# A change to a kernel

A Trainium2 kernel in raw Bass. Each change is traced through the code before it is run; then its result is given, and at the end why.

## The inputs

From the reference program:

~~~python
kernel_name = 'mk_prb_d1_jaxref_r8_0d6f52'
_drawn_inputs = setup_inputs
def setup_inputs(seed: int=0):
    np.random.seed(seed)
    _w = jnp.asarray
    def _L0_attn_setup():
        import jax, jax.numpy as jnp
        import numpy as np
        DIM_IN, DIM_K, DIM_V, N_QUERY = (128, 128, 128, 8)
        def _kaiming_uniform(key, shape):
            fan_in = shape[-2] if len(shape) > 1 else shape[-1]
            gain = 1.0 / np.sqrt(3.0)
            bound = gain * np.sqrt(3.0 / fan_in)
            return jax.random.uniform(key, shape, jnp.float32, -bound, bound)
        key = jax.random.key(seed)
        kx, kq, kk, kv, ko = jax.random.split(key, 5)
        x = jax.random.normal(kx, (4, 256, DIM_IN), dtype=jnp.float32)
        proj_q = _kaiming_uniform(kq, (N_QUERY, DIM_IN, DIM_K))
        proj_k = _kaiming_uniform(kk, (DIM_IN, DIM_K))
        proj_v = _kaiming_uniform(kv, (DIM_IN, DIM_V))
        proj_o = _kaiming_uniform(ko, (N_QUERY, DIM_IN, DIM_V))
        return {'x': x, 'proj_q': proj_q, 'proj_k': proj_k, 'proj_v': proj_v, 'proj_o': proj_o}
    _L0_attn_in = _L0_attn_setup()
    def _L0_ffn_setup():
        import jax, jax.numpy as jnp
        import numpy as np
        A, M, H = (4, 128, 128)
        E, N = (8, 512)
        key = jax.random.key(seed)
        kx, k1, k2 = jax.random.split(key, 3)
        x = jax.random.normal(kx, (A, M, H), dtype=jnp.float32)
        w1 = jax.random.normal(k1, (E, H, N), dtype=jnp.float32) * 0.02
        w2 = jax.random.normal(k2, (E, N, H), dtype=jnp.float32) * 0.02
        return {'x': x, 'w1': w1, 'w2': w2}
    _L0_ffn_in = _L0_ffn_setup()
    _d = {'L0_attn_x': _L0_attn_in['x'], 'L0_attn_proj_q': _L0_attn_in['proj_q'], 'L0_attn_proj_k': _L0_attn_in['proj_k'], 'L0_attn_proj_v': _L0_attn_in['proj_v'], 'L0_attn_proj_o': _L0_attn_in['proj_o'], 'L0_ffn_w1': _L0_ffn_in['w1'], 'L0_ffn_w2': _L0_ffn_in['w2']}
    _x0 = _d['L0_attn_x']
    _d['L0_attn_x'] = jax.random.normal(jax.random.fold_in(jax.random.key(seed), 1), (8, 1024, 128), dtype=_x0.dtype)
    del _x0
    return _d
def setup_inputs(seed=0):
    import zlib
    import numpy as np
    out = dict(_drawn_inputs(seed))
    spreads = {}
    factors = {}
    for name, (base, spread) in spreads.items():
        noise = np.random.default_rng([zlib.crc32(name.encode()), seed]).standard_normal(out[name].shape)
        drawn = base * np.exp(spread * noise) if base else spread * noise
        out[name] = jnp.asarray(drawn.astype(out[name].dtype))
    for name, factor in factors.items():
        out[name] = (out[name] * factor).astype(out[name].dtype)
    return out
~~~

## The kernel

This version passes the check below. Parts that the changes do not touch are left out, as marked.

~~~python
import math
import concourse.bass as bass
from concourse import mybir
from contextlib import ExitStack
F32, F16, U32 = mybir.dt.float32, mybir.dt.float16, mybir.dt.uint32
ALU = mybir.AluOpType
ACT = mybir.ActivationFunctionType
AX_X, AX_XY = mybir.AxisListType.X, mybir.AxisListType.XY
P = 128
EPS = 1e-5
TINY = 2.0 ** -100
EXPONENT = 0x7F800000
LOG_BOOST = math.log(16.0)
def attention_ffn(nc, x, wq, wk, wv, wo, w1, w2, out):
    B, N, D = x.shape
    H = wq.shape[0]
    E, _, M = w1.shape
    assert D == P and N == 1024 and H == 8 and M == 512
    NT = N // P
    HT = NT // 2
    TILES = B * NT
    PAIRS = B * H
    BLOCKS = 2 * PAIRS
    UNITS = 4 * BLOCKS
    PERIODS = UNITS + 9
    MC = M // P
    YW = P + 2
    BANK = 512
    SB = 6
    PR = 4
    RING = 12
    KEEP = 3 * NT
    AHEAD = NT + 2
    FIRST_TILES = ((0, HT), (HT, HT), (NT, AHEAD - NT))
    x_tiles = x.rearrange("b (t p) d -> p (b t) d", p=P)
    out_tiles = out.rearrange("b (t p) d -> p (b t) d", p=P)
    ctx = ExitStack()
    with ctx:
        def sb(name, shape, dt):
            return ctx.enter_context(nc.sbuf_tensor(name, shape, dt))
        def pb(name, shape, dt=F32):
            return ctx.enter_context(nc.psum_tensor(name, shape, dt))
        def sem(name):
            return ctx.enter_context(nc.semaphore(name))
        xacc = sb("xacc", [P, TILES, D], F32)
        xn_hi = sb("xn_hi", [P, KEEP, D], F16)
        xn_lo = sb("xn_lo", [P, KEEP, D], F16)
# ... lines 48 to 66 left out
        scale = sb("scale", [P, 3], F32)
# ... lines 68 to 72 left out
        g_lo = sb("g_lo", [P, 2, BANK], F16)
        key_max = sb("key_max", [P, 2, P], F16)
        minus_max = sb("minus_max", [P, 2, P], F16)
        pr32 = sb("pr32", [P, PR, N], F32)
        pr_hi = sb("pr_hi", [P, RING, N], F16)
        pr_lo = sb("pr_lo", [P, RING, N], F16)
        t_hi = sb("t_hi", [P, BANK], F16)
        t_lo = sb("t_lo", [P, BANK], F16)
        recip = sb("recip", [P, 2, 2], F32)
        y_tmp = sb("y_tmp", [P, 2, 2, D], F32)
        ffn_tmp = sb("ffn_tmp", [P, D], F32)
        w1_sb = sb("w1_sb", [P, E, M], F32)
        w2_sb = sb("w2_sb", [P, E, MC, D], F32)
        w1T = sb("w1T", [P, E, M], F32)
        wkv = sb("wkv", [P, 2, P], F32)
        wkvT = sb("wkvT", [P, 2 * P], F32)
        wq_first = sb("wq_first", [P, H], F32)
        boost = sb("boost", [P, 1], F32)
        wq_sb = pr32[:, 0, :].rearrange("p (h k) -> p h k", h=H)
# ... lines 92 to 107 left out
            sem(n) for n in ("ln_stats", "ln_mean", "ln_var", "ln_rstd", "ln_xn32", "ln_hi", "xn_ready"))
        xT_ps, xT_ready = sem("xT_ps"), sem("xT_ready")
        g_ps, g_hi_ready, g_lo_ready = sem("g_ps"), sem("g_hi_ready"), sem("g_lo_ready")
        high_done, keys_max, turned, max_found, rowed, bias_ready = (
            sem(n) for n in ("high_done", "keys_max", "turned", "max_found", "rowed", "bias_ready"))
        scores_ready, exp_done, p_hi_ready, p_lo_ready = (
            sem(n) for n in ("scores_ready", "exp_done", "p_hi_ready", "p_lo_ready"))
        pv_done, t_hi_ready, t_lo_ready = sem("pv_done"), sem("t_hi_ready"), sem("t_lo_ready")
        y_ps, y_recip, y_scaled, y_added = sem("y_ps"), sem("y_recip"), sem("y_scaled"), sem("y_added")
        ffn_ps, ffn_scaled, ffn_added = sem("ffn_ps"), sem("ffn_scaled"), sem("ffn_added")
        w1_turned, w1_evacuated, f_ps, f_copied = (
            sem(n) for n in ("w1_turned", "w1_evacuated", "f_ps", "f_copied"))
        stored = sem("stored")
        block = ctx.enter_context(nc.Block())
        def x_hi(tile, count=1):
            return xT[:, 0, (tile % KEEP) * P:(tile % KEEP + count) * P]
        def x_lo(tile, count=1):
            return xT[:, 1, (tile % KEEP) * P:(tile % KEEP + count) * P]
        def batch_tile(k):
            return (k // (2 * H)) * NT
        def query_tile(k):
            return batch_tile(k) + (k % 2) * HT
        def head(k):
            return (k // 2) % H
        def bank(u, half):
            at = (2 * u + half) % SB
            return s_ps[:, at * BANK:(at + 1) * BANK]
        def both_banks(u):
            at = (2 * u) % SB
            return s_ps[:, at * BANK:(at + 2) * BANK]
        a_ps = s_ps[:, 4 * BANK:6 * BANK]
        def c_ps(half):
            return s_ps[:, (2 + half) * BANK:(3 + half) * BANK]
        def first_turned(first):
            return (t_ps[:, BANK:2 * BANK] if first == 0 else s_ps[:, 3 * BANK:4 * BANK]).bitcast(F16)
        def summing(n):
            return (n + 1) // 4 - 2
        def sum_bank(k):
            return t_ps[:, (k % 2) * BANK:(k % 2 + 1) * BANK]
        W1_BANK, FOLD_BANK = 0, 1
        FOLDS = {4: 0, 5: 1}
        def turn_bank(n):
            return sum_bank(FOLD_BANK) if n < 4 else sum_bank(summing(n) + 1)
        def maxima_turned(u):
            if u % 4 == 2:
                return bank(u + 1, 1)[:, 0:P // 2].bitcast(F16)
            return turn_bank(u)[:, 0:P // 2].bitcast(F16)
        def maxima_row(u):
            return turn_bank(u + 1)[:, 2 * P:3 * P]
        def ffn_tile(n):
            pair, at = divmod(n, 8)
            late = pair - (PAIRS - NT)
            if at == 4:
                tile = pair - 2 if late < 0 else PAIRS - NT - 1 + 2 * late
            elif at == 0 and late >= 0:
                tile = PAIRS - NT - 2 + 2 * late
            else:
                return None
            return tile if 0 <= tile < TILES else None
        def turn_tile(n):
            pair, at = divmod(n, 8)
            if n == 4:
                return NT
            return pair + NT if at == 0 and pair >= 1 and pair + NT < TILES else None
        def ln_slot(tile):
            return AHEAD + tile % 2
        def ln_tile(pair):
            return pair + AHEAD if 0 <= pair and pair + AHEAD < TILES else None
        def projected(k):
            return bank(4 * (k - 1) + 2, 1) if k >= 1 else sum_bank(0)
        def head_part(k, g):
            return bank(4 * k + 12 + g, 1)
        SPREAD = {5: 1, 9: 2}
        def amax_row(n):
            return bank(0, 0)[0:1, 0:P] if n is None else bank(n + 1, 0)[0:1, 0:P]
        def amax_spread_ps(n):
            return bank(0, 1)[:, 0:1] if n is None else bank(n + 2, 0)[:, 0:1]
        def ffn_part(n):
            return bank(n + 1, 0)[:, 0:D]
        F_CENTRED = 7
        def turned_part(n):
            return bank(n + 1, 0)[:, 0:P].bitcast(F16)
        @block.sync
        def _(sp):
            sp.dma_start(wkv[:, 0, :], wk).then_inc(kv_in, 16)
            sp.dma_start(wkv[:, 1, :], wv).then_inc(kv_in, 16)
            sp.dma_start(xacc[:, 0:HT, :], x_tiles[:, 0:HT, :]).then_inc(x_in[0], 16)
            sp.dma_start(xacc[:, HT:NT, :], x_tiles[:, HT:NT, :]).then_inc(x_in[1], 16)
            sp.dma_start(wo_sb, wo.rearrange("h d v -> d h v")).then_inc(o_in, 16)
            sp.dma_start(xacc[:, NT:AHEAD, :], x_tiles[:, NT:AHEAD, :]).then_inc(x_in[2], 16)
            sp.dma_start(w1_sb[:, :, :], w1.rearrange("e h n -> h e n")).then_inc(w1_in, 16)
            sp.dma_start(xacc[:, AHEAD:2 * NT, :], x_tiles[:, AHEAD:2 * NT, :]).then_inc(x_in[3], 16)
            sp.dma_start(w2_sb[:, :, :, :], w2.rearrange("e (c p) d -> p e c d", p=P)).then_inc(w2_in, 16)
            sp.dma_start(xacc[:, 2 * NT:TILES, :], x_tiles[:, 2 * NT:TILES, :]).then_inc(x_in[4], 16)
            for b in range(B):
                for half in range(2):
                    k = 2 * (b * H + H - 1) + half
                    first = query_tile(k)
                    sp.wait_ge(ffn_added, first + HT)
                    sp.wait_ge(y_added, 2 * k + 2)
                    sp.dma_start(out_tiles[:, first:first + HT, :], xacc[:, first:first + HT, :]).then_inc(stored, 16)
            sp.wait_ge(stored, 16 * 2 * B)
        @block.gpsimd
        def _(pool):
            pool.memset(ident[:, :], 0.0).then_inc(consts, 1)
            pool.memset(minus_half[:, :], -0.5).then_inc(consts, 1)
            pool.wait_ge(consts, 1)
            pool.affine_select(out=ident[:, :], in_=ident[:, :], compare_op=ALU.not_equal, fill=1.0,
                               base=0, pattern=[[-1, P]], channel_multiplier=1).then_inc(consts, 1)
            pool.wait_ge(consts, 3)
            pool.tensor_copy(centre[:, :], ident[:, :]).then_inc(consts, 1)
# ... lines 219 to 222 left out
            def first_rstd(g):
                first, count = FIRST_TILES[g]
                pool.wait_ge(ln_var, g + 1)
                pool.tensor_tensor(rstd[:, first:first + count], var_eps[:, first:first + count],
                                   minus_half[:, 0:count], ALU.pow).then_inc(ln_rstd, count)
            def xn_low(tile, row, tiles):
                pool.wait_ge(ln_hi, tile + tiles)
                if tile:
                    pool.wait_ge(xn_ready, tile)
                at = tile % KEEP
                pool.tensor_tensor(xn_lo[:, at:at + tiles, 1:D], xn32[:, row:row + tiles, 1:D],
                                   xn_hi[:, at:at + tiles, 1:D], ALU.subtract).then_inc(xn_ready, tiles)
            first_rstd(0)
            first_rstd(1)
# ... lines 237 to 239 left out
            def normalise_next(tile):
                pool.wait_ge(ln_rstd, tile + 1)
                pool.wait_ge(ln_hi, tile)
                pool.wait_ge(xn_ready, tile)
                slot = ln_slot(tile)
                pool.tensor_scalar(xn32[:, 0, 1:D], xacc[:, tile, 1:D], mean_var[:, slot, 0:1],
                                   rstd[:, slot:slot + 1], ALU.subtract, ALU.mult).then_inc(ln_xn32, 1)
            def p_low(u):
                pool.wait_ge(p_hi_ready, u + 1)
                pool.tensor_tensor(pr_lo[:, u % RING, :], pr32[:, u % PR, :], pr_hi[:, u % RING, :], ALU.subtract)\
                    .then_inc(p_lo_ready, 1)
            def add_head(k, g, ffn_adds):
                tile = query_tile(k) + 2 * g
                acc = xacc[:, tile:tile + 2, :]
                if ffn_adds >= 1:
                    pool.wait_ge(ffn_added, ffn_adds)
                if k >= 1 or g >= 1:
                    pool.wait_ge(y_added, 2 * k + g)
                pool.wait_ge(y_scaled, 2 * k + g + 1)
                pool.tensor_tensor(acc, acc, y_tmp[:, g, :, :], ALU.add).then_inc(y_added, 1)
            def add_ffn(tile, head_adds):
                acc = xacc[:, tile, :]
                pool.wait_ge(y_added, head_adds)
                pool.wait_ge(ffn_scaled, tile + 1)
                pool.tensor_tensor(acc, acc, ffn_tmp[:, :], ALU.add).then_inc(ffn_added, 1)
            head_adds = ffn_adds = 0
            for n in range(PERIODS + 1):
                k, at = divmod(n, 4)
                if n == 2:
                    xn_low(NT, NT, AHEAD - NT)
                if 1 <= n < UNITS:
                    p_low(n - 1)
                if at == 0 and 0 <= k - 3 < BLOCKS:
                    add_head(k - 3, 0, ffn_adds)
                    head_adds += 1
                if (tile := ffn_tile(n)) is not None:
# ... lines 276 to 281 left out
                    if n % 8 == 0:
                        slot = ln_slot(tile)
                        pool.wait_ge(ln_var, tile - AHEAD + len(FIRST_TILES) + 1)
                        pool.tensor_tensor(rstd[:, slot:slot + 1], var_eps[:, slot:slot + 1], minus_half[:, 0:1], ALU.pow)\
                            .then_inc(ln_rstd, 1)
                    if n % 8 == 1:
                        normalise_next(tile)
                    if n % 8 == 4:
                        xn_low(tile, 0, 1)
        @block.scalar
        def _(act):
            act.dma_start(wq_sb, wq.rearrange("h d k -> d h k")).then_inc(q_in, 16)
            act.wait_ge(consts, 3)
            act.activation(ident16[:, :], ident[:, :], ACT.Copy).then_inc(consts, 1)
            def split_high(tile, row, tiles):
                act.wait_ge(ln_xn32, tile + tiles)
                if tile > NT:
                    act.wait_ge(ln_hi, tile)
                at = tile % KEEP
                act.activation(xn_hi[:, at:at + tiles, 1:D], xn32[:, row:row + tiles, 1:D], ACT.Copy)\
                   .then_inc(ln_hi, tiles)
            def empty_w1(e):
                act.wait_ge(w1_turned, e + 1)
                act.activation(w1T[:, e, :], sum_bank(W1_BANK), ACT.Copy).then_inc(w1_evacuated, 1)
            def high_of_a(first, count):
                heads = a_ps.rearrange("p (h k) -> p h k", h=H)[:, first:first + count, :]
                act.activation(a_hi[:, first:first + count, :], heads, ACT.Copy, scale=inv_scale[:, 0:1])\
                   .then_inc(hi_ready, 1)
            def empty_c(half):
                act.wait_ge(folded, half + 2)
                act.activation(c32[:, half * BANK:(half + 1) * BANK], c_ps(half), ACT.Copy).then_inc(c_copied, 1)
            split_high(0, 0, HT)
            split_high(HT, HT, HT)
            act.wait_ge(transposed, 3)
            act.activation(woT, s_ps[:, N:2 * N], ACT.Copy).then_inc(evacuated, 1)
            act.wait_ge(scales, 1)
            high_of_a(0, 1)
            def g_high(k):
                act.wait_ge(g_ps, k + 1)
                act.activation(g_hi[:, k % 2, :], projected(k), ACT.Copy).then_inc(g_hi_ready, 1)
            def exponentials(u):
                act.wait_ge(scores_ready, u + 1)
                if u >= PR:
                    act.wait_ge(p_lo_ready, u - PR + 1)
                act.activation(pr32[:, u % PR, :], both_banks(u), ACT.Exp, bias=boost[:, 0:1], scale=scale[:, 0:1])\
                   .then_inc(exp_done, 1)
            def p_high(u):
                act.wait_ge(exp_done, u + 1)
                if u >= RING:
                    act.wait_ge(pv_done, (u - RING) // 4 + 1)
                act.activation(pr_hi[:, u % RING, :], pr32[:, u % PR, :], ACT.Copy).then_inc(p_hi_ready, 1)
            def t_high(k):
                act.wait_ge(pv_done, k + 1)
                if k >= 1:
                    act.wait_ge(y_ps, 2 * k)
                act.activation(t_hi[:, :], sum_bank(k), ACT.Copy).then_inc(t_hi_ready, 1)
            g_high(0)
            empty_c(0)
            high_of_a(1, H - 1)
            empty_c(1)
            for n in range(PERIODS):
                k, at = divmod(n, 4)
                if n < 4:
                    empty_w1(2 * n)
                if at == 1 and k + 1 < BLOCKS:
                    g_high(k + 1)
                if at == 2 and 0 <= k - 2 < BLOCKS:
                    t_high(k - 2)
                if 1 <= n <= UNITS:
                    exponentials(n - 1)
                if at == 2 and 2 <= n <= UNITS + 1:
                    p_high(n - 2)
                if at != 1 and 1 <= n <= UNITS:
                    p_high(n - 1)
                if n % 8 == 4 and (tile := ln_tile(n // 8 - 1)) is not None:
                    split_high(tile, 0, 1)
                if n == 7:
                    act.wait_ge(scales, 2)
                    act.activation(c_hi[:, :, 0:P], c32[:, :].rearrange("p (h k) -> p h k", h=H), ACT.Copy,
                                   scale=inv_scale[:, 1:2]).then_inc(hi_ready, 1)
        @block.tensor
        def _(pe):
            def three_pass(dst, lhs_hi, lhs_lo, rhs_hi, rhs_lo, start=True, stop=True):
                pe.matmul(dst, lhs_hi, rhs_hi, start=start, stop=False)
                pe.matmul(dst, lhs_hi, rhs_lo, start=False, stop=False)
                return pe.matmul(dst, lhs_lo, rhs_hi, start=False, stop=stop)
            def keep_going(count):
                for n in range(count):
                    pe.matmul(sum_bank(0).rearrange("p (n c) -> p n c", c=P), ident16[:, :],
                              ident16[:, :].unsqueeze(1).to_broadcast([P, 4, P]), start=True, stop=True)
# ... lines 372 to 374 left out
            for n in range(2):
                last = pe.matmul(t_ps[:, n * P:(n + 1) * P], wkv[:, n, :], centre[:, :], start=True, stop=True)
            last.then_inc(transposed, 1)
            pe.wait_ge(q_in, 16)
            for h in range(H):
                last = pe.transpose(s_ps[:, h * P:(h + 1) * P], wq_sb[:, h, :], ident[:, :])
            last.then_inc(transposed, 1)
            pe.wait_ge(kv_ready, 1)
            keep_going(5)
            pe.wait_ge(evacuated, 1)
            for h in range(H):
                last = pe.matmul(a_ps[:, h * P:(h + 1) * P], wqT[:, h, :], wkvT[:, 0:P], start=True, stop=True)
            last.then_inc(folded, 1)
            pe.wait_ge(o_in, 16)
            for h in range(H):
                last = pe.transpose(s_ps[:, N + h * P:N + (h + 1) * P], wo_sb[:, h, :], ident[:, :])
            last.then_inc(transposed, 1)
            def fold_c(half):
                pe.wait_ge(evacuated, 2)
                if half == 1:
                    pe.wait_ge(xT_ready, NT)
                pe.matmul(c_ps(half), wkvT[:, P:2 * P], woT[:, half * BANK:(half + 1) * BANK], start=True, stop=True)\
                  .then_inc(folded, 1)
            def turn_tiles(first):
                pe.wait_ge(xn_ready, first + HT)
                if first:
                    pe.wait_ge(evacuated, 2)
                for t in range(first, first + HT):
                    at = (t - first) * 2 * P
                    pe.transpose(first_turned(first)[:, at:at + P], xn_hi[:, t, :], ident16[:, :])
                    last = pe.transpose(first_turned(first)[:, at + P:at + 2 * P], xn_lo[:, t, :], ident16[:, :])
                last.then_inc(xT_ps, 1)
            def row_of_amax(weight, n):
                pe.wait_ge(amax_ready, weight + 1)
                pe.matmul(amax_row(n), amax[:, weight:weight + 1], ident[:, :], start=True, stop=True)\
                  .then_inc(amax_rowed, 1)
            def spread_amax(weight, n):
                pe.wait_ge(amax_found, weight + 1)
                pe.matmul(amax_spread_ps(n), ones_row[0:1, :], amax_one[0:1, weight:weight + 1], start=True, stop=True)\
                  .then_inc(amax_spread, 1)
            def turn_w1(e):
                if e == 0:
                    pe.wait_ge(w1_in, 16)
                    pe.wait_ge(g_lo_ready, 1)
                else:
                    pe.wait_ge(w1_evacuated, e)
                for c in range(MC):
                    last = pe.transpose(sum_bank(W1_BANK)[:, c * P:(c + 1) * P], w1_sb[:, e, c * P:(c + 1) * P], ident[:, :])
                last.then_inc(w1_turned, 1)
            def project(k):
                tile = query_tile(k)
                pe.wait_ge(xT_ready, tile + HT)
                three_pass(projected(k), a_hi[:, head(k), :], a_lo[:, head(k), :], x_hi(tile, HT), x_lo(tile, HT))\
                    .then_inc(g_ps, 1)
            def high_pass(u, half):
                k, j = divmod(u, 4)
                if half == 0:
                    if j == 0:
                        pe.wait_ge(g_hi_ready, k + 1)
                        pe.wait_ge(xT_ready, batch_tile(k) + NT)
                    if (tile := ffn_tile(u - 1)) is not None:
                        pe.wait_ge(ffn_scaled, tile + 1)
                    if (tile := turn_tile(u - 1)) is not None:
                        pe.wait_ge(xT_ready, tile + 1)
                    if u >= 3:
                        pe.wait_ge(exp_done, u - 2)
                    if u == 1:
                        pe.wait_ge(c_copied, 1)
                    if u == F_CENTRED + 1:
                        pe.wait_ge(f_copied, 2)
                    if u - 1 in SPREAD:
                        pe.wait_ge(amax_found, SPREAD[u - 1] + 1)
                    if u - 2 in SPREAD:
                        pe.wait_ge(scales, SPREAD[u - 2] + 1)
                else:
                    if j == 2 and k + 1 < BLOCKS:
                        pe.wait_ge(g_lo_ready, k + 2)
                    if j == 0 and k >= 3:
                        pe.wait_ge(y_scaled, 2 * (k - 3) + 1)
                    if j == 1 and k >= 3:
                        pe.wait_ge(y_scaled, 2 * (k - 3) + 2)
                    if j == 3:
                        pe.wait_ge(max_found, u)
                    if u == 1:
                        pe.wait_ge(c_copied, 2)
                dst = bank(u, half)
                keys = batch_tile(k) + half * HT
                for i in range(HT):
                    last = pe.matmul(dst[:, i * P:(i + 1) * P], x_hi(keys + i), g_hi[:, k % 2, j * P:(j + 1) * P],
                                     start=i == 0, stop=False, skip_group_check=True)
                if half == 1:
                    last.then_inc(high_done, 1)
            def low_passes(u):
# ... lines 468 to 471 left out
                for t in range(NT):
# ... lines 473 to 475 left out
                    last = pe.matmul(dst, x_lo(batch_tile(k) + t), g_hi[:, k % 2, j * P:(j + 1) * P],
                                     start=False, stop=True, skip_group_check=True)
                last.then_inc(scores_ready, 1)
            def turn_keys_max(u):
                pe.wait_ge(keys_max, u + 1)
                if u >= 1:
                    pe.wait_ge(bias_ready, u)
                if u == 7:
                    pe.wait_ge(f_copied, 1)
                if u == 4:
                    pe.wait_ge(w1_evacuated, E)
                pe.transpose(maxima_turned(u), key_max[:, u % 2, :], ident16[:, :]).then_inc(turned, 1)
            def max_to_row(u):
                pe.wait_ge(max_found, u + 1)
                if u == 3:
                    pe.wait_ge(w1_evacuated, E)
                if u % 4 == 2 and summing(u) >= 0:
                    pe.wait_ge(t_lo_ready, summing(u) + 1)
                pe.matmul(maxima_row(u), minus_max[:, u % 2, :], ident16[:, :], start=True, stop=True)\
                  .then_inc(rowed, 1)
            def weigh(k, t, first, rest):
                tile = (batch_tile(k) + t) % KEEP
                at = (4 * k) % RING
                p_hi, p_lo = pr_hi[:, at:at + 4, t * P:(t + 1) * P], pr_lo[:, at:at + 4, t * P:(t + 1) * P]
                dst = sum_bank(k).rearrange("p (j c) -> p j c", j=4)
                if first:
                    if t == 0:
                        pe.wait_ge(p_lo_ready, 4 * k + 4)
                        if k >= 2:
                            pe.wait_ge(t_lo_ready, k - 1)
                        pe.wait_ge(bias_ready, min(4 * k + 6, UNITS))
                        if k == 1:
                            pe.wait_ge(f_copied, 1)
                    pe.matmul(dst, xn_hi[:, tile, :], p_hi, start=t == 0, stop=False)
                if rest:
                    pe.matmul(dst, xn_hi[:, tile, :], p_lo, start=False, stop=False)
                    done = pe.matmul(dst, xn_lo[:, tile, :], p_hi, start=False, stop=t == NT - 1)
                    if t == NT - 1:
                        done.then_inc(pv_done, 1)
            def fold_ffn(e):
                if e == 0:
                    pe.wait_ge(w2_in, 16)
                    pe.wait_ge(w1_evacuated, E)
                    pe.wait_ge(max_found, 4)
                    pe.wait_ge(bias_ready, 3)
                for c in range(MC):
                    last = pe.matmul(sum_bank(FOLD_BANK)[:, 0:D], w1T[:, e, c * P:(c + 1) * P], w2_sb[:, e, c, :],
                                     start=e == 0 and c == 0, stop=e == E - 1 and c == MC - 1)
                if e == E - 1:
                    last.then_inc(f_ps, 1)
            def chunk(n, place, first=True, rest=True):
                if n < 4 and rest:
                    turn_w1(2 * n + place)
                if n in FOLDS and rest:
                    for e in range(2):
                        fold_ffn(4 * FOLDS[n] + 2 * place + e)
                k, t = summing(n), 2 * ((n + 1) % 4) + 1 + place
                if t == NT:
                    k, t = k + 1, 0
                if 0 <= k < BLOCKS:
                    weigh(k, t, first, rest)
            def head_out(k, g):
                c_h, c_l = c_hi[:, head(k), :], c_lo[:, head(k), :]
                dst = head_part(k, g)
                for q in range(2):
                    cols = slice((2 * g + q) * P, (2 * g + q + 1) * P)
                    last = three_pass(dst[:, q * 256:q * 256 + YW], t_hi[:, cols], t_lo[:, cols], c_h, c_l)
                last.then_inc(y_ps, 1)
            def small_products(n):
                k, at = divmod(n, 4)
# ... lines 546 to 558 left out
                if at == 3 and 0 <= k - 2 < BLOCKS:
                    if k == 2:
                        pe.wait_ge(weights_ready, 3)
                    pe.wait_ge(t_lo_ready, k - 1)
                    if k >= 3:
                        pe.wait_ge(y_scaled, 2 * (k - 2))
                    head_out(k - 2, 0)
                if (tile := ffn_tile(n)) is not None:
                    pe.wait_ge(weights_ready, 4)
                    three_pass(ffn_part(n), x_hi(tile), x_lo(tile), f_hi[:, :], f_lo[:, :]).then_inc(ffn_ps, 1)
                if (tile := turn_tile(n)) is not None:
                    pe.wait_ge(xn_ready, tile + 1)
                    pe.transpose(turned_part(n)[:, 0:P], xn_hi[:, tile % KEEP, :], ident16[:, :])
                    pe.transpose(turned_part(n)[:, P:2 * P], xn_lo[:, tile % KEEP, :], ident16[:, :]).then_inc(xT_ps, 1)
                if at == 0 and 0 <= k - 3 < BLOCKS:
                    head_out(k - 3, 1)
            keep_going(8)
            row_of_amax(0, None)
            turn_tiles(0)
            spread_amax(0, None)
            keep_going(5)
            pe.wait_ge(weights_ready, 1)
            project(0)
            turn_tiles(HT)
            fold_c(0)
            for n in range(PERIODS):
                at = n % 4
                if n < UNITS:
                    high_pass(n, 0)
                if 1 <= n <= UNITS and at != 3:
                    max_to_row(n - 1)
                if n < UNITS:
                    high_pass(n, 1)
                if 1 <= n <= UNITS and at == 3:
                    max_to_row(n - 1)
                if n == 0:
                    fold_c(1)
                chunk(n, 0)
                small_products(n)
                if 1 <= n <= UNITS:
                    low_passes(n - 1)
                if at == 2:
                    chunk(n, 1, rest=False)
                if n < UNITS:
                    turn_keys_max(n)
                chunk(n, 1, first=at != 2)
        @block.vector
        def _(dve):
            dve.memset(xn_hi[:, :, 0:1], 1.0).then_inc(slot_set, 1)
            dve.memset(xn_lo[:, :, 0:1], 0.0).then_inc(slot_set, 1)
            dve.memset(boost[:, :], LOG_BOOST).then_inc(slot_set, 1)
            dve.memset(c_hi[:, :, P:YW], 0.0).then_inc(slot_set, 1)
            dve.memset(c_lo[:, :, P:YW], 0.0).then_inc(slot_set, 1)
            dve.memset(minus_max[:, :, :], 0.0).then_inc(slot_set, 1)
            dve.wait_ge(slot_set, 6)
            dve.memset(c_hi[0:1, :, P:P + 1], 1.0).then_inc(slot_set, 1)
            dve.memset(ones_row[:, :], 1.0).then_inc(slot_set, 1)
            dve.wait_ge(slot_set, 8)
            def tile_mean(slot):
                dve.bn_aggr(mean_var[:, slot, :], stats[:, slot, :]).then_inc(ln_mean, 1)
            def normalise(tile, slot, row):
                dve.tensor_scalar(xn32[:, row, 1:D], xacc[:, tile, 1:D], mean_var[:, slot, 0:1],
                                  rstd[:, slot:slot + 1], ALU.subtract, ALU.mult).then_inc(ln_xn32, 1)
            def split_high(tile, row, tiles):
                dve.wait_ge(ln_xn32, tile + tiles)
                dve.wait_ge(ln_hi, tile)
                at = tile % KEEP
                dve.tensor_copy(xn_hi[:, at:at + tiles, 1:D], xn32[:, row:row + tiles, 1:D]).then_inc(ln_hi, tiles)
            def find_amax(n, source):
                dve.tensor_reduce(amax[:, n:n + 1], source, AX_X, ALU.max, apply_absolute_value=True)\
                   .then_inc(amax_ready, 1)
            def reduce_amax(weight, n):
                dve.wait_ge(amax_rowed, weight + 1)
                dve.tensor_reduce(amax_one[0:1, weight:weight + 1], amax_row(n), AX_X, ALU.max).then_inc(amax_found, 1)
            def power_of_two(weight, n):
                dve.wait_ge(amax_spread, weight + 1)
                dve.tensor_scalar_max(amax_floor[:, weight:weight + 1], amax_spread_ps(n), TINY).then_inc(scales_a, 1)
                dve.wait_ge(scales_a, 2 * weight + 1)
                dve.tensor_scalar(scale[:, weight:weight + 1].bitcast(U32), amax_floor[:, weight:weight + 1].bitcast(U32),
                                  EXPONENT, None, ALU.bitwise_and).then_inc(scales_a, 1)
                dve.wait_ge(scales_a, 2 * weight + 2)
                dve.reciprocal(inv_scale[:, weight:weight + 1], scale[:, weight:weight + 1]).then_inc(scales, 1)
                dve.wait_ge(scales, weight + 1)
            def low_of_a(first, count):
                heads = a_ps.rearrange("p (h k) -> p h k", h=H)[:, first:first + count, :]
                dve.wait_ge(hi_ready, 1 if first == 0 else 2)
                dve.scalar_tensor_tensor(out=a_lo[:, first:first + count, :], in0=heads, scalar=inv_scale[:, 0:1],
                                         in1=a_hi[:, first:first + count, :], op0=ALU.mult, op1=ALU.subtract)\
                   .then_inc(weights_ready, 1)
            dve.wait_ge(transposed, 1)
            dve.tensor_copy(wkvT[:, :], t_ps[:, 0:2 * P]).then_inc(kv_ready, 1)
            def tile_stats(g):
                first, count = FIRST_TILES[g]
                dve.wait_ge(x_in[g], 16)
                for t in range(first, first + count):
                    dve.bn_stats(stats[:, t, :], xacc[:, t, :]).then_inc(ln_stats, 1)
            def tile_means(g):
                first, count = FIRST_TILES[g]
                for t in range(first, first + count):
                    dve.wait_ge(ln_stats, t + 1)
                    tile_mean(t)
                dve.wait_ge(ln_mean, first + count)
                dve.tensor_scalar_add(var_eps[:, first:first + count], mean_var[:, first:first + count, 1], EPS)\
                   .then_inc(ln_var, 1)
            def normalise_first(g, begin=0, end=HT):
                first, count = FIRST_TILES[g]
                dve.wait_ge(ln_rstd, first + count)
                for t in range(first + begin, first + min(end, count)):
                    normalise(t, t, t)
            def copy_first(first):
                dve.wait_ge(xT_ps, first // HT + 1)
                dve.tensor_copy(xT[:, :, first * P:(first + HT) * P].rearrange("p k (t c) -> p k t c", c=P),
                                first_turned(first).rearrange("p (t k c) -> p k t c", k=2, c=P)).then_inc(xT_ready, HT)
# ... lines 672 to 693 left out
            def g_low(k):
                dve.wait_ge(g_hi_ready, k + 1)
                dve.tensor_tensor(g_lo[:, k % 2, :], projected(k), g_hi[:, k % 2, :], ALU.subtract).then_inc(g_lo_ready, 1)
            def max_of_keys(u):
                dve.wait_ge(high_done, u + 1)
                dve.tensor_reduce(key_max[:, u % 2, :], both_banks(u).rearrange("p (t q) -> p q t", q=P),
                                  AX_X, ALU.max).then_inc(keys_max, 1)
            def find_max(u):
                dve.wait_ge(turned, u + 1)
                dve.tensor_reduce(minus_max[:, u % 2, 0:1], maxima_turned(u), AX_X, ALU.max, negate=True)\
                   .then_inc(max_found, 1)
            def place_bias(u):
                k, j = divmod(u, 4)
                dve.wait_ge(rowed, u + 1)
                if j == 0:
                    dve.wait_ge(g_lo_ready, k + 1)
                dve.tensor_copy(g_lo[0:1, k % 2, j * P:(j + 1) * P], maxima_row(u)[0:1, :]).then_inc(bias_ready, 1)
            def p_low_last():
                u = UNITS - 1
                dve.wait_ge(p_hi_ready, u + 1)
                dve.tensor_tensor(pr_lo[:, u % RING, :], pr32[:, u % PR, :], pr_hi[:, u % RING, :], ALU.subtract)\
                   .then_inc(p_lo_ready, 1)
            def t_low(k):
                dve.wait_ge(t_hi_ready, k + 1)
                dve.tensor_tensor(t_lo[:, :], sum_bank(k), t_hi[:, :], ALU.subtract).then_inc(t_lo_ready, 1)
            def scale_head(k, g):
                count = 2 * k + g + 1
                y = head_part(k, g).rearrange("p (q c) -> p q c", c=256)
                dve.wait_ge(y_ps, count)
                dve.reciprocal(recip[:, g, :], y[:, :, P]).then_inc(y_recip, 1)
                if count > 2:
                    dve.wait_ge(y_added, count - 2)
                dve.wait_ge(y_recip, count)
                dve.scalar_tensor_tensor(out=y_tmp[:, g, :, :], in0=y[:, :, 0:D], scalar=scale[:, 1:2],
                                         in1=recip[:, g, :].unsqueeze(2).to_broadcast([P, 2, D]),
                                         op0=ALU.mult, op1=ALU.mult).then_inc(y_scaled, 1)
            def scale_ffn(n, tile):
                dve.wait_ge(ffn_ps, tile + 1)
                if tile >= 1:
                    dve.wait_ge(ffn_added, tile)
                dve.tensor_scalar(ffn_tmp[:, :], ffn_part(n), scale[:, 2:3], None, ALU.mult).then_inc(ffn_scaled, 1)
            def copy_turned(n, tile):
                at = (tile % KEEP) * P
                dve.wait_ge(xT_ps, tile - NT + 3)
                dve.tensor_copy(xT[:, :, at:at + P], turned_part(n)[:, 0:2 * P].rearrange("p (k c) -> p k c", k=2))\
                   .then_inc(xT_ready, 1)
# ... lines 740 to 767 left out
            def before_bias(n):
                pair, at = divmod(n, 8)
                if at == 0 and (tile := ln_tile(pair)) is not None:
                    if pair == 0:
                        dve.wait_ge(x_in[3], 16)
                    if tile == 2 * NT:
                        dve.wait_ge(x_in[4], 16)
                    dve.bn_stats(stats[:, ln_slot(tile), :], xacc[:, tile, :]).then_inc(ln_stats, 1)
                if at == 1 and (tile := ln_tile(pair)) is not None:
                    dve.wait_ge(ln_stats, tile + 1)
                    dve.wait_ge(ln_xn32, tile - 1)
                    tile_mean(ln_slot(tile))
                if at == 3 and (tile := ln_tile(pair)) is not None:
                    dve.wait_ge(ln_mean, tile + 1)
                    slot = ln_slot(tile)
                    dve.tensor_scalar_add(var_eps[:, slot:slot + 1], mean_var[:, slot, 1:2], EPS).then_inc(ln_var, 1)
                if n < 4:
                    dve.wait_ge(w1_turned, 2 * n + 2)
                    dve.tensor_copy(w1T[:, 2 * n + 1, :], sum_bank(W1_BANK)).then_inc(w1_evacuated, 1)
                if n == 0:
                    normalise_first(2)
                if n == 1:
                    split_high(NT, NT, AHEAD - NT)
                if n == 4:
                    dve.wait_ge(c_copied, 2)
                    find_amax(1, c32[:, :])
                if n == 8:
                    dve.wait_ge(f_copied, 2)
                    find_amax(2, f32w[:, :])
                if n == 8:
                    dve.wait_ge(hi_ready, 3)
                    dve.scalar_tensor_tensor(out=c_lo[:, :, 0:P], in0=c32[:, :].rearrange("p (h k) -> p h k", h=H),
                                             scalar=inv_scale[:, 1:2], in1=c_hi[:, :, 0:P],
                                             op0=ALU.mult, op1=ALU.subtract).then_inc(weights_ready, 1)
                if n == 11:
                    dve.wait_ge(hi_ready, 4)
                    dve.scalar_tensor_tensor(out=f_lo[:, :], in0=f32w[:, :], scalar=inv_scale[:, 2:3], in1=f_hi[:, :],
                                             op0=ALU.mult, op1=ALU.subtract).then_inc(weights_ready, 1)
            g_low(0)
            for n in range(PERIODS):
                if 1 <= n <= UNITS:
                    place_bias(n - 1)
                if n < UNITS:
                    max_of_keys(n)
                between_maxima(n)
                if n < UNITS:
                    find_max(n)
                before_bias(n)
                if n == UNITS + 1:
                    p_low_last()
            last = query_tile(BLOCKS - 1) + 2
            dve.wait_ge(y_scaled, 2 * BLOCKS)
            dve.wait_ge(ffn_added, TILES)
            dve.wait_ge(y_added, 2 * BLOCKS - 4)
            dve.tensor_tensor(xacc[:, last:last + 2, :], xacc[:, last:last + 2, :], y_tmp[:, 1, :, :], ALU.add)\
               .then_inc(y_added, 1)
_INS = ['L0_attn_x', 'L0_attn_proj_q', 'L0_attn_proj_k', 'L0_attn_proj_v', 'L0_attn_proj_o', 'L0_ffn_w1', 'L0_ffn_w2']
def kernel(**inputs):
    import numpy as _np
    import concourse.bacc as _bacc
    from concourse import mybir as _mybir
    from concourse.bass_utils import run_bass_kernel_spmd as _run
    nc = _bacc.Bacc("TRN2", target_bir_lowering=False, num_devices=1)
    arrays, args = {}, []
    for name in _INS:
        a = _np.ascontiguousarray(inputs[name])
        arrays[f"in_{name}_dram"] = a
        args.append(nc.dram_tensor(f"in_{name}_dram", a.shape, _mybir.dt.from_np(a.dtype), kind="ExternalInput").ap())
    shape = inputs['L0_attn_x'].shape
    args.append(nc.dram_tensor("out_0_dram", shape, _mybir.dt.float32, kind="ExternalOutput").ap())
    attention_ffn(nc, *args)
    r = _run(nc, [arrays], core_ids=[0])
    return r.results[0]["out_0_dram"]
~~~

## The check

Each version is built for the chip and then run in the instruction-level simulator with its race detector on. The run must end, and the outputs must be finite and agree with the reference within bounds. A version can fail by a data race, a semaphore race, a deadlock, NaN or inf, wrong values, a read of memory that it has not written, or a refusal by the build. The simulator fills memory that was never written with NaN and refuses most reads of bytes that still belong to an earlier tile. The race detector takes semaphore waits and drains, with what follows from them, as order. Queue order serves between TensorE's matmuls and transposes, except in the row-tile case below; on another engine it does not order a compute instruction's write after an earlier compute instruction's read, whatever the distance. It also counts as data races, when nothing orders them, two engines on one PSUM bank and 32-partition quadrant, reads included; two matmuls from different row tiles of one tiling mode into one bank and quadrant; and two Pool instructions in which different Q7 cores both read or both write the same 16 partitions, the cores being counted from each operand's start partition. A wait on an engine's compute instruction covers its earlier compute instructions. Most reads of SBUF or PSUM bytes last written under another tensor's name are refused, padding included.

## Change 1, to the kernel above

~~~diff
--- before.py
+++ after.py
@@ -22,7 +22,7 @@
     PAIRS = B * H
     BLOCKS = 2 * PAIRS
     UNITS = 4 * BLOCKS
-    PERIODS = UNITS + 9
+    LAST = BLOCKS - 1
     MC = M // P
     YW = P + 2
     BANK = 512
@@ -173,6 +173,8 @@
             return AHEAD + tile % 2
         def ln_tile(pair):
             return pair + AHEAD if 0 <= pair and pair + AHEAD < TILES else None
+        def queries(both, half):
+            return both[:, half * 2 * P:(half + 1) * 2 * P]
         def projected(k):
             return bank(4 * (k - 1) + 2, 1) if k >= 1 else sum_bank(0)
         def head_part(k, g):
@@ -199,14 +201,19 @@
             sp.dma_start(xacc[:, AHEAD:2 * NT, :], x_tiles[:, AHEAD:2 * NT, :]).then_inc(x_in[3], 16)
             sp.dma_start(w2_sb[:, :, :, :], w2.rearrange("e (c p) d -> p e c d", p=P)).then_inc(w2_in, 16)
             sp.dma_start(xacc[:, 2 * NT:TILES, :], x_tiles[:, 2 * NT:TILES, :]).then_inc(x_in[4], 16)
+            def store(b, half, first, count, sums):
+                k = 2 * (b * H + H - 1) + half
+                tile = query_tile(k) + first
+                sp.wait_ge(ffn_added, query_tile(k) + HT)
+                sp.wait_ge(y_added, 2 * k + sums)
+                sp.dma_start(out_tiles[:, tile:tile + count, :], xacc[:, tile:tile + count, :]).then_inc(stored, 16)
             for b in range(B):
-                for half in range(2):
-                    k = 2 * (b * H + H - 1) + half
-                    first = query_tile(k)
-                    sp.wait_ge(ffn_added, first + HT)
-                    sp.wait_ge(y_added, 2 * k + 2)
-                    sp.dma_start(out_tiles[:, first:first + HT, :], xacc[:, first:first + HT, :]).then_inc(stored, 16)
-            sp.wait_ge(stored, 16 * 2 * B)
+                store(b, 0, 0, HT, 2)
+                if b < B - 1:
+                    store(b, 1, 0, HT, 2)
+            store(B - 1, 1, 0, 2, 1)
+            store(B - 1, 1, 2, 2, 2)
+            sp.wait_ge(stored, 16 * (2 * B + 1))
         @block.gpsimd
         def _(pool):
             pool.memset(ident[:, :], 0.0).then_inc(consts, 1)
@@ -263,7 +270,7 @@
                 pool.wait_ge(ffn_scaled, tile + 1)
                 pool.tensor_tensor(acc, acc, ffn_tmp[:, :], ALU.add).then_inc(ffn_added, 1)
             head_adds = ffn_adds = 0
-            for n in range(PERIODS + 1):
+            for n in range(UNITS + 2):
                 k, at = divmod(n, 4)
                 if n == 2:
                     xn_low(NT, NT, AHEAD - NT)
@@ -288,6 +295,9 @@
                         normalise_next(tile)
                     if n % 8 == 4:
                         xn_low(tile, 0, 1)
+            add_head(LAST - 1, 0, TILES)
+            add_head(LAST - 1, 1, TILES)
+            add_head(LAST, 0, TILES)
         @block.scalar
         def _(act):
             act.dma_start(wq_sb, wq.rearrange("h d k -> d h k")).then_inc(q_in, 16)
@@ -335,11 +345,15 @@
                 if k >= 1:
                     act.wait_ge(y_ps, 2 * k)
                 act.activation(t_hi[:, :], sum_bank(k), ACT.Copy).then_inc(t_hi_ready, 1)
+            def t_high_last(half):
+                act.wait_ge(pv_done, LAST + 1 + half)
+                act.wait_ge(y_ps, 2 * LAST - 1 + half)
+                act.activation(queries(t_hi, half), queries(sum_bank(LAST + half), half), ACT.Copy).then_inc(t_hi_ready, 1)
             g_high(0)
             empty_c(0)
             high_of_a(1, H - 1)
             empty_c(1)
-            for n in range(PERIODS):
+            for n in range(UNITS + 3):
                 k, at = divmod(n, 4)
                 if n < 4:
                     empty_w1(2 * n)
@@ -359,6 +373,8 @@
                     act.wait_ge(scales, 2)
                     act.activation(c_hi[:, :, 0:P], c32[:, :].rearrange("p (h k) -> p h k", h=H), ACT.Copy,
                                    scale=inv_scale[:, 1:2]).then_inc(hi_ready, 1)
+            for half in range(2):
+                t_high_last(half)
         @block.tensor
         def _(pe):
             def three_pass(dst, lhs_hi, lhs_lo, rhs_hi, rhs_lo, start=True, stop=True):
@@ -512,6 +528,23 @@
                     done = pe.matmul(dst, xn_lo[:, tile, :], p_hi, start=False, stop=t == NT - 1)
                     if t == NT - 1:
                         done.then_inc(pv_done, 1)
+            def weigh_last(slot):
+                half = slot // 4
+                units = slice((4 * LAST) % RING + 2 * half, (4 * LAST) % RING + 2 * half + 2)
+                dst = queries(sum_bank(LAST + half), half).rearrange("p (j c) -> p j c", j=2)
+                if slot % 4 == 0:
+                    pe.wait_ge(t_lo_ready, LAST - 1 + half)
+                if slot == 0:
+                    pe.wait_ge(bias_ready, UNITS)
+                for t in (2 * (slot % 4), 2 * (slot % 4) + 1):
+                    tile = (batch_tile(LAST) + t) % KEEP
+                    p_hi, p_lo = pr_hi[:, units, t * P:(t + 1) * P], pr_lo[:, units, t * P:(t + 1) * P]
+                    pe.wait_ge(p_lo_ready, UNITS - 2 if half == 0 else UNITS + t // HT)
+                    pe.matmul(dst, xn_hi[:, tile, :], p_hi, start=t == 0, stop=False)
+                    pe.matmul(dst, xn_hi[:, tile, :], p_lo, start=False, stop=False)
+                    done = pe.matmul(dst, xn_lo[:, tile, :], p_hi, start=False, stop=t == NT - 1)
+                    if t == NT - 1:
+                        done.then_inc(pv_done, 1)
             def fold_ffn(e):
                 if e == 0:
                     pe.wait_ge(w2_in, 16)
@@ -532,7 +565,7 @@
                 k, t = summing(n), 2 * ((n + 1) % 4) + 1 + place
                 if t == NT:
                     k, t = k + 1, 0
-                if 0 <= k < BLOCKS:
+                if 0 <= k < LAST:
                     weigh(k, t, first, rest)
             def head_out(k, g):
                 c_h, c_l = c_hi[:, head(k), :], c_lo[:, head(k), :]
@@ -581,7 +614,7 @@
             project(0)
             turn_tiles(HT)
             fold_c(0)
-            for n in range(PERIODS):
+            for n in range(UNITS + 3):
                 at = n % 4
                 if n < UNITS:
                     high_pass(n, 0)
@@ -602,6 +635,21 @@
                 if n < UNITS:
                     turn_keys_max(n)
                 chunk(n, 1, first=at != 2)
+            for slot in range(8):
+                weigh_last(slot)
+                if slot == 2:
+                    pe.wait_ge(t_lo_ready, LAST)
+                    head_out(LAST - 1, 0)
+                if slot == 3:
+                    pe.wait_ge(y_scaled, 2 * (LAST - 1))
+                    head_out(LAST - 1, 1)
+                if slot == 6:
+                    pe.wait_ge(t_lo_ready, LAST + 1)
+                    pe.wait_ge(y_scaled, 2 * LAST - 1)
+                    head_out(LAST, 0)
+            pe.wait_ge(t_lo_ready, LAST + 2)
+            pe.wait_ge(y_scaled, 2 * LAST)
+            head_out(LAST, 1)
         @block.vector
         def _(dve):
             dve.memset(xn_hi[:, :, 0:1], 1.0).then_inc(slot_set, 1)
@@ -708,11 +756,17 @@
                 if j == 0:
                     dve.wait_ge(g_lo_ready, k + 1)
                 dve.tensor_copy(g_lo[0:1, k % 2, j * P:(j + 1) * P], maxima_row(u)[0:1, :]).then_inc(bias_ready, 1)
-            def p_low_last():
+            def p_low_last(half):
                 u = UNITS - 1
+                keys = slice(half * HT * P, (half + 1) * HT * P)
                 dve.wait_ge(p_hi_ready, u + 1)
-                dve.tensor_tensor(pr_lo[:, u % RING, :], pr32[:, u % PR, :], pr_hi[:, u % RING, :], ALU.subtract)\
+                dve.wait_ge(p_lo_ready, u + half)
+                dve.tensor_tensor(pr_lo[:, u % RING, keys], pr32[:, u % PR, keys], pr_hi[:, u % RING, keys], ALU.subtract)\
                    .then_inc(p_lo_ready, 1)
+            def t_low_last(half):
+                dve.wait_ge(t_hi_ready, LAST + 1 + half)
+                dve.tensor_tensor(queries(t_lo, half), queries(sum_bank(LAST + half), half), queries(t_hi, half), ALU.subtract)\
+                   .then_inc(t_lo_ready, 1)
             def t_low(k):
                 dve.wait_ge(t_hi_ready, k + 1)
                 dve.tensor_tensor(t_lo[:, :], sum_bank(k), t_hi[:, :], ALU.subtract).then_inc(t_lo_ready, 1)
@@ -804,7 +858,7 @@
                     dve.scalar_tensor_tensor(out=f_lo[:, :], in0=f32w[:, :], scalar=inv_scale[:, 2:3], in1=f_hi[:, :],
                                              op0=ALU.mult, op1=ALU.subtract).then_inc(weights_ready, 1)
             g_low(0)
-            for n in range(PERIODS):
+            for n in range(UNITS + 1):
                 if 1 <= n <= UNITS:
                     place_bias(n - 1)
                 if n < UNITS:
@@ -813,8 +867,15 @@
                 if n < UNITS:
                     find_max(n)
                 before_bias(n)
-                if n == UNITS + 1:
-                    p_low_last()
+            p_low_last(0)
+            t_low(LAST - 1)
+            p_low_last(1)
+            scale_head(LAST - 1, 0)
+            scale_head(LAST - 1, 1)
+            t_low_last(0)
+            scale_head(LAST, 0)
+            t_low_last(1)
+            scale_head(LAST, 1)
             last = query_tile(BLOCKS - 1) + 2
             dve.wait_ge(y_scaled, 2 * BLOCKS)
             dve.wait_ge(ffn_added, TILES)
~~~

### Trace

1. Hunks in order, with B=8, NT=8, BLOCKS=128, UNITS=512, LAST=127.
 - `PERIODS` (521) goes and `LAST` comes.
 - `queries` slices 256 columns of a 512-column buffer or bank.
 - SP: `store`; the last block goes out in two halves, with `y_added` thresholds 2k+1 and 2k+2.
 - Pool: loop to n=513, then `add_head` for (126,0), (126,1), (127,0).
 - ACT: loop to n=514, then `t_high_last`, touching `t_hi`, `pv_done`, `y_ps`.
 - PE: `weigh_last`; `chunk` limited to k<127; loop to n=514; a tail of eight slots with four `head_out`.
 - DVE: `p_low_last` halved, `t_low_last`; loop to n=512; an explicit tail.

2. Are trips lost when the loops shorten? On PE, `summing(514)` = 515//4-2 = 126, so `chunk(514, 0)` does t=7 of block 126 and raises `pv_done` to 127. `chunk(514, 1)` turns into k=127, t=0 and is skipped by `0 <= k < LAST`. `head_out(125, 0)` runs at n=511 and `head_out(125, 1)` at n=512; the tail holds the four others. `ffn_tile` ends at pair 60, n=484. ACT reaches `t_high(126)` at n=514, and p_high(511) at n=512. None is lost.

3. DVE: `between_maxima` is left out, so its calls are not seen. High pass half 1 of unit 4k+1 waits `y_scaled, 2 * (k - 3) + 2`, and `max_of_keys(4k+1)` waits for that pass, so `scale_head(k-3, 1)` must stand at or before period 4k; for 125 that is 512, inside `range(UNITS + 1)`. `t_low(126)` needs `pv_done` 127, raised in PE period 514, so it belongs to the tail. The Pool lines around `ffn_tile` are partly left out; `add_head(125, 1)` must be there by n=513, which cannot be read.

4. `weigh_last` sources: (4*127)%12 = 4, so half 0 reads ring slots 4 and 5 (units 508, 509), half 1 slots 6 and 7. Half 0 waits `p_lo_ready` 510, all of it from Pool. Half 1 waits 512 for t<4 and 513 for t>=4. Can Pool and DVE mix on that semaphore? Pool's last is p_low(510), making 511; `dve.wait_ge(p_lo_ready, u + half)` with u=511 holds DVE until Pool is finished. The counts have one meaning.

5. `weigh_last` banks: half 0 goes to `sum_bank(127)`, bank 1, columns 0-255; half 1 to `sum_bank(128)`, bank 0, columns 256-511. Bank 1 was last read by t_low(125) (`t_lo_ready` 126, waited at slot 0) and by the maxima row (`bias_ready, UNITS`). Bank 0 was read by t_high(126) and t_low(126); slot 4 waits `t_lo_ready` 127. The PSUM page says `first_mm` clears the bits of the whole bank on its quadrants; each bank has one group open here, so nothing is lost.

6. `head_part` banks: (126,0) is (2*516+1)%6 = 1, (126,1) is 3, (127,0) is 3, (127,1) is 5. Unit 510 used banks 0 and 1, unit 511 banks 2 and 3. Could exponentials(511) still be reading bank 3? Before slot 2's head_out PE waits `t_lo_ready, LAST`; t_low(126) follows `p_low_last(0)` on DVE, which waited `p_hi_ready` 512, after `exp_done` 512. Ordered. For (127,0) over (126,1), both in bank 3, slot 6 waits only `y_scaled` 253, which is scale_head(126,0). The same slot waits `t_lo_ready` 128, which t_low_last(0) gives after scale_head(126,1) in DVE's queue; a wait covers earlier instructions. Bank 5 was scaled for (125,0) long before.

7. `t_hi` and `t_lo` halves: `t_high_last(0)` waits `y_ps` 253, so head_out(126,0), the reader of columns 0-255, is done; half 1 waits 254. `t_low_last` follows through `t_hi_ready` 128 and 129. The operands are sliced PSUM and SBUF of the same kinds as in `t_high` and `t_low`.

8. Does the tail deadlock? PE slots 0-1 and slot 2's `weigh_last` need only earlier work. Slot 2's head_out needs t_low(126), which needs ACT n=514, which needs `pv_done` 127 and `y_ps` 252, both given in the PE loop. DVE's scale_head(126,0) needs `y_ps` 253 from slot 2; slot 6 needs `p_lo_ready` 513, given earlier on DVE, and t_low_last(0), which needs slot 3. No cycle. `stored`: 8+7+2 = 17 DMAs, against 16*(2*8+1). Agrees.

9. `y_added` has two incrementing engines: Pool through `add_head`, and DVE through its final add. Pool's increments make 252 at (125,1), 253 at (126,0), 254 at (126,1), and one more at (127,0). DVE's add is the remaining one. Which wait separates them? Before the change SP waited 2*127+2 = 256, the sum of all, so either order served.

10. Now `store(B - 1, 1, 0, 2, 1)` waits `y_added, 2 * k + sums` = 255 and then reads `xacc` tiles `query_tile(127)` and the next, which Pool's add_head(127,0) updates. Is DVE's add ordered after that Pool add? DVE's waits are `y_scaled, 2 * BLOCKS` (its own), `ffn_added, TILES`, and `y_added, 2 * BLOCKS - 4` = 252. The highest earlier one is in scale_head(127,1): count = 256, `dve.wait_ge(y_added, count - 2)` = 254. Neither reaches 255.

11. Is there an indirect order? scale_head(127,1) waits `y_ps` 256; head_out(127,1) on PE waits `t_lo_ready` 129 and `y_scaled` 254, neither from Pool. add_head(127,0) waits `y_scaled` 255 and `y_added` 254; nothing on PE, ACT or DVE waits for its result. So Pool's (127,0) and DVE's last add are concurrent, and either can bring `y_added` from 254 to 255. If DVE is first, SP stores the two tiles while Pool is still adding into them.

12. Lower thresholds stay sound: Pool's waits of 253 and 254, and the store for k=126 at 254, cannot be met by DVE, which adds only after seeing 254. The last store at 256 needs both.

13. Weighing: the weighing, bank and half-buffer accesses close on printed waits. The one fault is SP's wait for 255 on `y_added`, which Pool's add or DVE's add can meet with no order between them. It stands whatever the timing, as the detector goes by waits. The same fault leaves the DMA read unordered against Pool's write, but its root is the shared count. The forecast is a semaphore race on `y_added`.

Verdict before the run: it fails with a semaphore race (chance of passing: 7 in 100).

### Result

The version failed with a semaphore race.

~~~text
SemaphoreRace: DVE (I-36431) increments semaphore 154:y_added from 255 to 256 and is not ordered after SP (I-109)'s wait for it >= 255, which can be met by Pool (I-2855) (incremented it to 255) and also by this update: on hardware the wait may pass after either.
~~~

## Trying a fix

Steps 9 to 11 found it: SP's wait for `y_added` >= 255 can be met by Pool (I-2855) or by DVE (I-36431), whose own wait stops at 252. The repair must order DVE's increment after Pool's 255th; raising that wait does so without another semaphore.

~~~diff
--- before.py
+++ after.py
@@ -880,5 +880,5 @@
             dve.wait_ge(y_scaled, 2 * BLOCKS)
             dve.wait_ge(ffn_added, TILES)
-            dve.wait_ge(y_added, 2 * BLOCKS - 4)
+            dve.wait_ge(y_added, 2 * BLOCKS - 1)
             dve.tensor_tensor(xacc[:, last:last + 2, :], xacc[:, last:last + 2, :], y_tmp[:, 1, :, :], ALU.add)\
                .then_inc(y_added, 1)
~~~

All 255 earlier increments are Pool's, so DVE's add becomes the only 256th and is ordered after those that SP counts. SP's 255 then also orders its store after Pool's last write. The new wait closes no cycle: `add_head(LAST, 0, TILES)` needs `y_scaled` 255, given earlier on DVE. Both halves of the last store remain. The risk left is a second fault behind this one, in the tail's shared banks or in unprinted lines. Chance of passing: 90 in 100.

The patched version passed the check.

The run confirms that no fault remains in this check; the patched version was not run on a chip. The patch cures the fault: Pool alone makes the first 255 counts. That count rests in part on left-out lines, since the printed Pool loop calls `add_head` only with g = 0; the pass agrees with it, as DVE's wait for 255 was met. It also adds order that the data do not need, since the closing DVE add and Pool's `add_head(LAST, 0, TILES)` touch different tiles. Their overlap is given up; a separate semaphore for DVE's add, for which the last store would wait as well, would keep it. So the try's "must order" is too strong: ordering DVE's increment was one repair of at least two. Both halves of the last store remain.

## Why change 1 failed

The rule behind the message is this: an increment that a wait did not count, but that can also meet it in place of one that it counted, races with it unless it is ordered after the wait or after the increments that the wait counted. In the kernel before the change both engines also shared `y_added`, but SP's last threshold was 2*127+2, the sum of all, and DVE could not be among the first 254.

By the code a chip could be harmed: if DVE came first, the DMA could store tiles before Pool's add landed. The message says that on hardware the wait may pass after either increment. How often that would happen was not measured.

The trace in hindsight. Steps 9 to 11 decided it, and the message confirms the threshold and both engines. Step 3 is false in "for 125 that is 512". The bound comes from unit 4k+1 with k-3 = 125, so unit 513, but the last unit is 511; the largest k is 127, which gives block 124 at period 508. The place of block 125's `scale_head` therefore rests on the left-out `between_maxima`. Step 3 also leaves `add_head(125, 1)` to unseen Pool lines, and says so. The unordered DMA read named in step 13 has the same root, and the patched version lacks it, since 255 can come only from Pool there. The patched version, which keeps the lines of the bank and half-buffer steps, passed the check.

To carry over. When a wait asks for less than a semaphore's full count, list every engine that increments that semaphore and check that each increment which the wait does not count is ordered after the wait or after the increments that it counts.
